# Attention layers with linear, grouped-query and gated variants plus expert feed-forwards

A Trainium2 kernel in raw Bass, and a series of changes to it. Each change is traced through the code, then its result is given.

The kernel loads all weights but the expert weights `ew` once and then runs a loop of 16 passes, one batch element per pass, in which the sync engine brings in `x` and `ew` and stores `ov`. The tensor engine issues the matmuls and transposes, and the scalar and vector engines evacuate PSUM and do the exponentials, norms, gating and elementwise work. `psum_plan` deals 174 named PSUM uses in turn over a ring of seven banks, and each bank has a full and a free semaphore: `take` and `give` stand on the tensor side, `full` and `free` on the reading side, and `evacuated` waits until a use has been read out. Many hand-offs of SBUF data use named semaphores through `done` and `wait`, with the expected count built from the pass number and `PER`. Inside the vector engine, `link` makes the engine wait on its own `dve_chain` before a dependent instruction.

## The inputs

The reference program's inputs, by name, type and shape:

~~~text
L0_attn_x: float32 [16, 256, 128]
L0_attn_Wqkv: float32 [128, 3072]
L0_attn_Wout: float32 [1024, 128]
L0_attn_bout: float32 [128]
L0_ffn_ln1_w: float32 [128]
L0_ffn_ln2_w: float32 [128]
L0_ffn_wqkv: float32 [192, 128]
L0_ffn_wo: float32 [128, 128]
L0_ffn_gate_w: float32 [8, 128]
L0_ffn_w13: float32 [8, 512, 128]
L0_ffn_w2: float32 [8, 128, 256]
L1_attn_Wq: float32 [128, 1024]
L1_attn_Wk: float32 [128, 1024]
L1_attn_Wv: float32 [128, 1024]
L1_attn_Wg: float32 [128, 1024]
L1_attn_bg: float32 [1024]
L1_attn_Wo: float32 [1024, 128]
L1_attn_ln1_w: float32 [128]
L1_attn_ln1_b: float32 [128]
L1_attn_ln2_w: float32 [128]
L1_attn_ln2_b: float32 [128]
L1_attn_W1: float32 [128, 512]
L1_attn_b1: float32 [512]
L1_attn_W2: float32 [512, 128]
L1_attn_b2: float32 [128]
L1_ffn_Wg: float32 [128, 8]
L1_ffn_bg: float32 [8]
L1_ffn_W1: float32 [8, 128, 512]
L1_ffn_b1: float32 [8, 512]
L1_ffn_W2: float32 [8, 512, 128]
L1_ffn_b2: float32 [8, 128]
~~~

## The kernel

This version passes the check below. Parts that the changes do not touch are left out, as marked.

~~~python
from contextlib import ExitStack
import concourse.bass as bass
import numpy as np
from concourse import mybir
B, N, D = 16, 256, 128
P = 128
NT = N // P
H, DH = 16, 64
NP = H // 2
INNER = H * DH
NHF, NKV, HD = 16, 4, 8
GR = NHF // NKV
E = 8
F0 = 256
F1 = 512
CH = 64
NC = N // CH
V1 = HD + 1
V0 = DH + 1
NEG = -3.0e38
RING = 7
def psum_plan():
    names = ["xT"]
    names += [f"q{j}" for j in range(4)]
    names += [f"k{t}{c}" for t in range(2) for c in range(2)]
    names += [f"v{t}{c}" for t in range(2) for c in range(2)]
    names += [f"rq{j}" for j in range(2)] + [f"rs{j}" for j in range(2)] + ["rk", "v9"]
    names += [f"kv{j}" for j in range(4)]
    names += [f"num{t}{j}" for t in range(2) for j in range(4)]
    names += [f"oT{t}{c}" for t in range(2) for c in range(2)]
    names += ["s0"]
    names += [f"sc{n}" for n in range(12)]
    names += [f"pT{n}" for n in range(12)]
    names += ["pv", "aT", "wo", "hT", "gate"]
    for e in range(E + 1):
        if e < E:
            names += [f"a{e}", f"b{e}"]
        if e:
            names += [f"y{e - 1}"]
    names += ["zT"]
    names += [f"lq{j}" for j in range(4)] + ["ssq"] + [f"lk{j}" for j in range(4)]
    names += [f"tk{t}{c}" for t in range(2) for c in range(2)]
    names += [f"z{t}{c}" for t in range(2) for c in range(2)]
    names += ["rqT"] + [f"rep{j}" for j in range(4)]
    names += [f"tv{t}{c}" for t in range(2) for c in range(2)]
    names += [f"d{t}{c}" for t in range(2) for c in range(2)]
    names += [f"s{t}{c}" for t in range(2) for c in range(2)]
    names += [f"te{t}{c}" for t in range(2) for c in range(2)]
    names += [f"la{j}" for j in range(4)]
    names += [f"st{n}{hh}" for n in range(NC - 1) for hh in range(2)]
    names += [f"o{j}" for j in range(4)]
    names += ["wo1", "gate1", "z2T", "ohT", "f0", "f1", "w2", "b2y"]
    for e in range(E + 1):
        if e < E:
            names += [f"h{e}0", f"h{e}1"]
        if e:
            names += [f"yy{e - 1}"]
    plan, uses = {}, [0] * RING
    for i, name in enumerate(names):
        bank = i % RING
        uses[bank] += 1
        plan[name] = (bank, uses[bank])
    return plan, uses
PLAN, USES = psum_plan()
PER = {'act_chain': 10, 'eq': 4, 'ek': 4, 'p_ready': 12, 'sq_done': 4, 'ks': 4, 'a_ready': 2, 'dec_half': 4, 'gelu_half': 2,
       'dve_chain': 108, 'q0_part': 3, 'k0_part': 3, 'ez_clamped': 2, 'at3_ready': 2, 'kd_part': 3, 'ew0_free': 4, 'ew1_free': 4}
def build(nc, A, out, debug=None):
    dt = mybir.dt
    f32, b16 = dt.float32, dt.bfloat16
    ALU, ACT, AX = mybir.AluOpType, mybir.ActivationFunctionType, mybir.AxisListType
    ctx = ExitStack()
    with ctx:
        def sb(name, shape, d=f32):
            return ctx.enter_context(nc.sbuf_tensor(name, shape, d))
        wqkv0 = sb("wqkv0", [P, 3 * INNER])
        wout0 = sb("wout0", [P, NP, D])
        boutb = sb("boutb", [P, D])
        wrope = sb("wrope", [P, 10, P])
# ... lines 79 to 118 left out
        small = sb("small", [P, 512])
        idx8 = sb("idx8", [P, NT, 8], dt.uint32)
        qt = sb("qt", [P, NP, N])
        big = sb("big", [P, 2 * INNER + NT * H * V0 + 2 * INNER])
        reg = sb("reg", [P, 12 * 512])
        kvb = sb("kvb", [P, NP, 2 * V0])
        pbd = sb("pbd", [P, NT, 2, NP, P])
        st = sb("st", [P, NC - 1, NP, P])
        cd = sb("cd", [P, NP, NC])
        rqT = sb("rqT_s", [H, N])
        ohT = sb("ohT_s", [E, N])
        aT = sb("aT_s", [P, N])
        v9 = sb("v9_s", [P, NT, NKV, V1])
        kr = sb("kr", [P, N])
        ao = sb("ao", [P, NT, D])
        print("sbuf left", nc.sbuf_bytes_remaining)
        k_tok = big[:, 0:2 * INNER].rearrange("p (t f) -> p t f", t=NT)
        v_tok = big[:, 2 * INNER:2 * INNER + NT * H * V0].rearrange("p (t h v) -> p t h v", t=NT, v=V0)
        o_tok = big[:, 2 * INNER + NT * H * V0:].rearrange("p (t f) -> p t f", t=NT)
        oT = big[:, 0:2 * INNER].rearrange("p (a n) -> p a n", a=NP)
        a_tok = o_tok
        pT = big[:, 0:12 * 512].rearrange("p (n k) -> p n k", n=12)
        e_q = reg[:, 0:2048].rearrange("p (a n) -> p a n", a=NP)
        e_k = reg[:, 2048:4096].rearrange("p (t f) -> p t f", t=NT)
        qr = qt[:, 0:4, :]
        qs = qt[:, 4:8, :]
        krs = sq[:, :, :].rearrange("p t d -> p (t d)")
        rp = reg[:, 4096:6144].rearrange("p (a n) -> p a n", a=8)
# ... lines 147 to 158 left out
        psum = ctx.enter_context(nc.psum_tensor("psum", [P, 8, 512], f32))
        sems, count = {}, {}
        def sem(name):
            if name not in sems:
                sems[name] = ctx.enter_context(nc.semaphore(name))
            return sems[name]
        for b in range(RING):
            sem(f"bank{b}_full"), sem(f"bank{b}_free")
        def done(ins, name, by=1):
            count[name] = count.get(name, 0) + 1
            assert by in (1, 16)
            ins.then_inc(sem(name), by)
        def bank(use):
            return psum[:, PLAN[use][0], :]
        it = {}
        def wait(eng, name, n=1, by=1):
            eng.wait_ge(sem(name), it[eng.engine] * (PER.get(name, 1) * by) + n * by)
        def full(eng, use):
            b, n = PLAN[use]
            eng.wait_ge(sem(f"bank{b}_full"), it[eng.engine] * USES[b] + n)
        def free(ins, use):
            ins.then_inc(sem(f"bank{PLAN[use][0]}_free"), 1)
        def take(pe, use):
            b, n = PLAN[use]
            pe.wait_ge(sem(f"bank{b}_free"), it[pe.engine] * USES[b] + n)
        def evacuated(eng, use):
            b, n = PLAN[use]
            eng.wait_ge(sem(f"bank{b}_free"), it[eng.engine] * USES[b] + n + 1)
        def give(ins, use):
            ins.then_inc(sem(f"bank{PLAN[use][0]}_full"), 1)
        def kd_b16(i):
            return reg[0:1, i * 512:(i + 1) * 512].bitcast(b16)
        blk = ctx.enter_context(nc.Block())
        NLOAD = [0]
        @blk.sync
        def _(sp):
            def load(dst, src):
                NLOAD[0] += 1
                sp.dma_start(dst, src).then_inc(sem("weights"), 16)
            load(wqkv0[:, :], A["wqkv0"])
            load(wrope[:, :, :], A["wrope"])
            load(ropec[:, :, :], A["ropec"])
            load(wv9[:, :], A["wv9"])
            load(wout0[:, :, :], A["wout0"])
            load(boutb[:, :], A["bout"].partition_broadcast(P))
            load(woT[:, :], A["woT"])
            load(gateT[:, :], A["gateT"])
            load(w13T[:, :, :], A["w13T"])
            load(w2T[:, :, :, :], A["w2T"])
            load(lqkvg[:, :], A["lqkvg"])
            load(lwo[:, :, :], A["lwo"])
            load(lw1[:, :], A["lw1"])
            load(lw2[:, :, :], A["lw2"])
            load(mg[:, :], A["mg"])
            load(mb2[:, :], A["mb2"])
            load(cols[:, :], A["cols"])
            load(bgb[:, :], A["bgm"].partition_broadcast(P))
            load(b2b[:, :], A["b2"].partition_broadcast(P))
            load(identb[:, :], A["identb"])
            load(cmask[:, :, :], A["cmask"])
            load(dmask[:, :, :], A["dmask"])
            load(ones3[:, :], A["ones3"])
            load(tri[:, :], A["tri"])
            load(strict[:, :], A["strict"])
            load(tri64[:, :], A["tri64"])
            load(ident[:, :], A["ident"])
            load(pairsel[:, :, :], A["pairsel"])
            load(headsel[:, :, :], A["headsel"])
            load(iota8[:, :], A["iota8"])
            load(big[0:1, 0:INNER], A["bg"])
            sp.wait_ge(sem("bg_split"), 1)
            for i in range(3):
                sp.dma_start(bg3[i:i + 1, :], kd_b16(i)).then_inc(sem("bg3_ready"), 16)
            with sp.Fori(0, B) as i:
                it[sp.engine] = i
                sp.wait_ge(sem("x_free"), i + 1)
                sp.dma_start(x[:, :, :], A["x"][i].rearrange("(t p) d -> p t d", p=P)).then_inc(sem("x_ready"), 16)
                for e in range(E):
                    sp.wait_ge(sem(f"ew{e % 2}_free"), i * (E // 2) + e // 2 + 1)
                    sp.dma_start(ew[:, e % 2, :], A["ew"][e]).then_inc(sem(f"ew{e % 2}_ready"), 16)
                wait(sp, "out_ready")
                sp.dma_start(out[i].rearrange("(t p) d -> p t d", p=P), ov[:, :, :]).then_inc(sem("stored"), 16)
            sp.wait_ge(sem("stored"), 16 * B)
        @blk.gpsimd
        def _(g):
            g.memset(kvb[:, :, :], 0.0).then_inc(sem("zeros"), 1)
            g.memset(st[:, :, :, :], 0.0).then_inc(sem("zeros"), 1)
            g.memset(pbd[:, :, :, :, :], 0.0).then_inc(sem("zeros"), 1)
            g.memset(v9[:, :, :, :], 1.0).then_inc(sem("zeros"), 1)
        @blk.tensor
        def _(pe):
            mm = nc.tensor.matmul
            def tr(dst, src, idn=None):
                k = src.shape[0]
                return nc.tensor.transpose(dst, src, ident[0:k, 0:k])
            for b in range(RING):
                pe.sem_inc(sem(f"bank{b}_free"), 1)
            pe.wait_ge(sem("weights"), 16 * NLOAD[0])
            pe.wait_ge(sem("bg3_ready"), 48)
            pe.wait_ge(sem("zeros"), 4)
            with pe.Fori(0, B) as i:
# ... lines 260 to 381 left out
                for t in range(NT):
                    last = mm(bank("gate")[:, t * E:(t + 1) * E], hT[:, t * P:(t + 1) * P], gateT[:, :], start=True, stop=True)
                give(last, "gate")
                for e in range(E + 1):
                    if e < E:
                        for name, off in (("a", 0), ("b", F0)):
                            take(pe, f"{name}{e}")
                            for c in range(2):
                                last = mm(bank(f"{name}{e}")[:, c * N:(c + 1) * N], w13T[:, e, off + c * P:off + (c + 1) * P], hT[:, :], start=True, stop=True)
                            give(last, f"{name}{e}")
                    if e:
# ... lines 393 to 407 left out
                for name, off in (("lq", 0), ("lk", INNER)):
                    for j in range(4):
                        take(pe, f"{name}{j}")
                        for a in range(2):
                            pr = 2 * j + a
                            last = mm(bank(f"{name}{j}")[:, a * N:(a + 1) * N], lqkvg[:, off + pr * P:off + (pr + 1) * P], zT, start=True, stop=True)
                        give(last, f"{name}{j}")
                    if name == "lq":
# ... lines 416 to 421 left out
                for name, off in (("tk", INNER), ("z", 3 * INNER)):
                    for t in range(NT):
                        for c in range(2):
                            use = f"{name}{t}{c}"
                            take(pe, use)
                            if name == "z":
                                mm(bank(use), ones3[:, :], bg3[:, c * 512:(c + 1) * 512], start=True, stop=False)
                            give(mm(bank(use), zT[:, t * P:(t + 1) * P], lqkvg[:, off + c * 512:off + (c + 1) * 512],
                                    start=(name != "z"), stop=True), use)
                wait(pe, "rq_ready")
                take(pe, "rqT")
# ... lines 433 to 436 left out
                for j in range(4):
                    take(pe, f"rep{j}")
                    for a in range(2):
                        last = mm(bank(f"rep{j}")[:, a * N:(a + 1) * N], headsel[:, 2 * j + a, :], rqT[:, :], start=True, stop=True)
                    give(last, f"rep{j}")
                for t in range(NT):
                    for c in range(2):
                        take(pe, f"tv{t}{c}")
                        give(mm(bank(f"tv{t}{c}"), zT[:, t * P:(t + 1) * P], lqkvg[:, 2 * INNER + c * 512:2 * INNER + (c + 1) * 512], start=True, stop=True), f"tv{t}{c}")
                for t in range(NT):
                    wait(pe, "at3_ready", t + 1)
                    for c in range(2):
                        take(pe, f"d{t}{c}")
                        mm(bank(f"d{t}{c}"), identb[:, :], dmask[:, :, :], start=True, stop=False)
                        give(mm(bank(f"d{t}{c}"), strict[:, :], at3[:, t, c::2, :], start=False, stop=True), f"d{t}{c}")
                evacuated(pe, "lk3")
                evacuated(pe, "rep3")
                for t in range(NT):
                    for c in range(2):
                        take(pe, f"s{t}{c}")
                        for ch in range(2):
                            for pr in range(NP):
                                cc = t * P + ch * CH
                                last = mm(bank(f"s{t}{c}")[ch * CH:(ch + 1) * CH, pr * CH:(pr + 1) * CH],
                                          kT[c * DH:(c + 1) * DH, pr, cc:cc + CH], qt[c * DH:(c + 1) * DH, pr, cc:cc + CH], start=True, stop=True)
                        give(last, f"s{t}{c}")
                for t in range(NT):
                    for c in range(2):
                        take(pe, f"te{t}{c}")
                        give(mm(bank(f"te{t}{c}"), strict[:, :], a_tok[:, t, c * 512:(c + 1) * 512], start=True, stop=True), f"te{t}{c}")
                for j in range(4):
                    take(pe, f"la{j}")
                    for a in range(2):
                        for t in range(NT):
                            last = mm(bank(f"la{j}")[:, a * N + t * P:a * N + (t + 1) * P], a_tok[:, t, (2 * j + a) * P:(2 * j + a + 1) * P], tri[:, :], start=True, stop=True)
                    give(last, f"la{j}")
                wait(pe, "kd_ready")
                evacuated(pe, "tv11")
                for n in range(NC - 1):
                    t, r0 = n // 2, (n % 2) * CH
                    for hh in range(2):
                        take(pe, f"st{n}{hh}")
                        for a in range(4):
                            pr = 4 * hh + a
                            last = mm(bank(f"st{n}{hh}")[:, a * P:(a + 1) * P], kd[r0:r0 + CH, t, pr * P:(pr + 1) * P],
                                      v_tok[r0:r0 + CH, t, 2 * pr:2 * pr + 2, 0:DH], start=True, stop=True)
                        give(last, f"st{n}{hh}")
                evacuated(pe, "s11")
                wait(pe, "qd_ready")
                evacuated(pe, "st21")
                for j in range(4):
                    take(pe, f"o{j}")
                    for a in range(2):
                        pr = 2 * j + a
                        for t in range(NT):
                            for c in range(2):
                                mm(bank(f"o{j}")[c * DH:(c + 1) * DH, a * N + t * P:a * N + (t + 1) * P],
                                   v_tok[:, t, 2 * pr + c, 0:DH], pbd[:, t, c, pr, :], start=True, stop=False)
                            for n in range(max(1, 2 * t), 2 * t + 2):
                                last = mm(bank(f"o{j}")[:, a * N + n * CH:a * N + (n + 1) * CH], st[:, n - 1, pr, :],
                                          el[:, pr, n * CH:(n + 1) * CH], start=False, stop=(n == 2 * t + 1))
                    give(last, f"o{j}")
                evacuated(pe, "o3")
# ... lines 500 to 505 left out
                for t in range(NT):
                    last = mm(bank("gate1")[:, t * E:(t + 1) * E], x1T[:, t * P:(t + 1) * P], mg[:, :], start=True, stop=True)
                give(last, "gate1")
                wait(pe, "z2_ready")
# ... lines 510 to 519 left out
                for j in range(2):
                    take(pe, f"f{j}")
                    for a in range(2):
                        last = mm(bank(f"f{j}")[:, a * N:(a + 1) * N], lw1[:, (2 * j + a) * P:(2 * j + a + 1) * P], hT[:, :], start=True, stop=True)
                    give(last, f"f{j}")
                evacuated(pe, "f1")
# ... lines 526 to 532 left out
                for t in range(NT):
                    last = mm(bank("b2y")[:, t * P:(t + 1) * P], ohT[:, t * P:(t + 1) * P], mb2[:, :], start=True, stop=True)
                give(last, "b2y")
                for e in range(E + 1):
# ... lines 537 to 552 left out
        @blk.scalar
        def _(act):
            af = nc.scalar.activation
            chain = [0]
            def link(ins):
                done(ins, "act_chain")
                chain[0] += 1
                wait(act, "act_chain", chain[0])
            def rstd(name, src, dst, scale, bias):
                wait(act, f"{name}_stat")
                link(af(dst, src, ACT.Ln, scale=scale, bias=bias))
                done(af(dst, dst, ACT.Exp, scale=-0.5), f"{name}_rstd")
            act.wait_ge(sem("weights"), 16 * NLOAD[0])
            with act.Fori(0, B) as i:
                it[act.engine] = i
# ... lines 568 to 611 left out
                for j in range(4):
                    full(act, f"lq{j}")
                    src = bank(f"lq{j}").rearrange("p (a n) -> p a n", a=2)
                    done(af(sqT[:, 2 * j:2 * j + 2, :], src, ACT.Square), "sq_done")
                    free(af(qt[:, 2 * j:2 * j + 2, :], src, ACT.Copy), f"lq{j}")
                for j in range(4):
                    full(act, f"lk{j}")
# ... lines 619 to 633 left out
                for t in range(NT):
                    wait(act, "ez_clamped", t + 1)
                    done(af(a_tok[:, t, :], a_tok[:, t, :], ACT.Ln, bias=1.0), "a_ready")
                for t in range(NT):
                    for c in range(2):
                        full(act, f"d{t}{c}")
                        for ch in range(2):
                            rows = slice(ch * CH, (ch + 1) * CH)
                            src = bank(f"d{t}{c}")[rows, :].rearrange("p (a n) -> p a n", a=NP)
                            ins = af(pbd[rows, t, c, :, ch * CH:(ch + 1) * CH], src, ACT.Exp, scale=-1.0 / DH)
                            if ch == 0:
                                done(ins, "dec_half")
# ... lines 646 to 669 left out
                            full(act, f"yy{e - 2}")
                        for a in range(2):
                            c = 2 * j + a
                            ins = af(r1[:, e % 2, c, :], bank(f"h{e}{j}")[:, a * N:(a + 1) * N], ACT.Relu,
                                     bias=cols[:, 8 + 4 * e + c:9 + 4 * e + c])
                        free(ins, f"h{e}{j}")
                evacuated(act, "yy7")
                done(af(sg[:, :, :], acc[:, :, :], ACT.Silu), "sg1_ready")
        @blk.vector
        def _(dve):
            v = nc.vector
            chain = [0]
            def link(ins):
                done(ins, "dve_chain")
                chain[0] += 1
                wait(dve, "dve_chain", chain[0])
            def stats(src, name):
                for t in range(NT):
                    link(v.bn_stats(small[:, 16 + 6 * t:22 + 6 * t], src[:, t, :]))
                for t in range(NT):
                    ins = v.bn_aggr(small[:, 2 * t:2 * t + 2], small[:, 16 + 6 * t:22 + 6 * t])
                    if t == 0:
                        link(ins)
                done(ins, f"{name}_stat")
                wait(dve, f"{name}_stat")
            def normed(dst, src, name, ready=None):
                stats(src, name)
                wait(dve, f"{name}_rstd")
                for t in range(NT):
                    ins = v.tensor_scalar(dst[:, t, :], src[:, t, :], small[:, 2 * t:2 * t + 1], small[:, 4 + t:5 + t], ALU.subtract, ALU.mult)
                    if t == NT - 1 and ready:
                        done(ins, ready)
                    else:
                        link(ins)
            def tok(ap):
                return ap.rearrange("p (t d) -> p t d", t=NT)
            dve.wait_ge(sem("weights"), 16 * NLOAD[0])
            ch0 = [0]
            def step(ins):
                ch0[0] += 1
                ins.then_inc(sem("setup_chain"), 1)
                dve.wait_ge(sem("setup_chain"), ch0[0])
# ... lines 712 to 719 left out
            dve.sem_inc(sem("x_free"), 1)
            dve.sem_inc(sem("ew0_free"), 1)
            dve.sem_inc(sem("ew1_free"), 1)
            with dve.Fori(0, B) as i:
                it[dve.engine] = i
                wait(dve, "x_ready", 1, 16)
                normed(xn, x, "ln0")
# ... lines 727 to 739 left out
                for j in range(4):
                    evacuated(dve, f"q{j}")
                    s = slice(2 * j, 2 * j + 2)
                    ins = v.scalar_tensor_tensor(out=qt[:, s, :], in0=e_q[:, s, :], scalar=1.0, in1=qt[:, s, :], op0=ALU.min, op1=ALU.add)
                    done(ins, "q0_ready" if j == 3 else "q0_part")
                for t in range(NT):
                    for c in range(2):
                        evacuated(dve, f"k{t}{c}")
                        s = slice(c * 512, (c + 1) * 512)
                        ins = v.scalar_tensor_tensor(out=k_tok[:, t, s], in0=e_k[:, t, s], scalar=1.0, in1=k_tok[:, t, s], op0=ALU.min, op1=ALU.add)
                        done(ins, "k0_ready" if 2 * t + c == 3 else "k0_part")
                for t in range(NT):
                    for c in range(2):
# ... lines 753 to 769 left out
                for j in range(4):
                    full(dve, f"kv{j}")
                    for c in range(2):
                        rows, cs = slice(c * DH, (c + 1) * DH), slice(c * V0, (c + 1) * V0)
                        src = bank(f"kv{j}").rearrange("p (a n) -> p a n", a=2)[rows, :, cs]
                        ins = v.tensor_copy(kvb[rows, 2 * j:2 * j + 2, cs], src)
                        if c == 0:
                            link(ins)
                    free(ins, f"kv{j}")
                for t in range(NT):
                    for j in range(4):
                        full(dve, f"num{t}{j}")
                        nm = bank(f"num{t}{j}").rearrange("p (a n) -> p a n", a=2)[:, :, 0:2 * V0].rearrange("p a (h v) -> p a h v", v=V0)
                        dn = small[:, 304 + 4 * (j % 2):308 + 4 * (j % 2)]
                        den = dn.rearrange("p (a h) -> p a h", a=2)
                        link(v.tensor_scalar(den, nm[:, :, :, DH], 1e-6, None, ALU.add))
                        link(v.reciprocal(dn, dn))
                        ot = o_tok[:, t, 256 * j:256 * (j + 1)].rearrange("p (a h v) -> p a h v", a=2, v=DH)
                        rb = dn.rearrange("p (a h o) -> p a h o", a=2, o=1).to_broadcast([P, 2, 2, DH])
                        free(v.tensor_tensor(ot, nm[:, :, :, 0:DH], rb, ALU.mult), f"num{t}{j}")
                done(v.tensor_tensor(qt[:, 0:4, :], rp[:, 0:4, :], rp[:, 4:8, :], ALU.add), "rope_ready")
                full(dve, "s0")
                free(v.tensor_tensor(s0[:, :, :], tok(bank("s0")[:, 0:N]), boutb[:, :].rearrange("p (o d) -> p o d", o=1).to_broadcast([P, NT, D]), ALU.add), "s0")
                for n in range(12):
                    hs = 4 if n < 4 else 2
                    full(dve, f"sc{n}")
                    sc = bank(f"sc{n}").rearrange("p (h k) -> p h k", h=hs)
                    nm = small[:, 320 + 4 * (n % 2):320 + 4 * (n % 2) + hs]
                    link(v.tensor_reduce(nm, sc, AX.X, ALU.max, negate=True))
                    nb = nm.rearrange("p (h o) -> p h o", o=1).to_broadcast([P, hs, 512 // hs])
                    if n == 0:
                        wait(dve, "rope_ready")
                    free(v.tensor_tensor(pp[:, n, :].rearrange("p (h k) -> p h k", h=hs), sc, nb, ALU.add), f"sc{n}")
                for n in range(1, 12, 2):
                    full(dve, f"pT{n}")
                    free(v.tensor_copy(pT[:, n, :], bank(f"pT{n}")), f"pT{n}")
                full(dve, "pv")
                pv = bank("pv")[:, 0:2 * NHF * V1].rearrange("p (h v) -> p h v", v=V1)
                link(v.reciprocal(small[:, 128:160].rearrange("p (h o) -> p h o", o=1), pv[:, :, HD:V1]))
                free(v.tensor_tensor(ao[:, :, :].rearrange("p t (h d) -> p (t h) d", d=HD), pv[:, :, 0:HD],
                                     small[:, 128:160].rearrange("p (h o) -> p h o", o=1).to_broadcast([P, 2 * NHF, HD]), ALU.mult), "pv")
                full(dve, "wo")
                free(v.tensor_tensor(x2[:, :, :], xn[:, :, :], tok(bank("wo")[:, 0:N]), ALU.add), "wo")
                wait(dve, "rms2_rstd")
                for t in range(NT):
                    ins = v.tensor_scalar(sq[:, t, :], x2[:, t, :], small[:, 12 + t:13 + t], None, ALU.mult)
                    if t == 0:
                        link(ins)
                done(ins, "h2_ready")
                full(dve, "gate")
                lg = small[:, 160:176].rearrange("p (t e) -> p t e", t=NT)
                free(v.tensor_copy(small[:, 160:176], bank("gate")[:, 0:NT * E]), "gate")
                evacuated(dve, "gate")
                m8 = small[:, 176:192].rearrange("p (t e) -> p t e", t=NT)
                for t in range(NT):
                    link(v.max(m8[:, t, :], lg[:, t, :]))
                for t in range(NT):
                    link(v.max_index(idx8[:, t, :], m8[:, t, :], lg[:, t, :]))
                done(v.tensor_tensor(small[:, 32:48].rearrange("p (t e) -> p t e", t=NT), lg, m8[:, :, 0:1].to_broadcast([P, NT, E]), ALU.subtract), "lg_ready")
                idf = small[:, 192:208].rearrange("p (t e) -> p t e", t=NT)
                link(v.tensor_copy(idf, idx8[:, :, :]))
                io = iota8[:, :].rearrange("p (o e) -> p o e", o=1).to_broadcast([P, NT, E])
                oh = small[:, 208:240].rearrange("p (k t e) -> p k t e", k=2, t=NT)
                for k in range(2):
                    link(v.tensor_tensor(oh[:, k, :, :], io, idf[:, :, k:k + 1].to_broadcast([P, NT, E]), ALU.is_equal))
                link(v.tensor_tensor(oh[:, 0, :, :], oh[:, 0, :, :], oh[:, 1, :, :], ALU.add))
                wait(dve, "eg_ready")
                gw = small[:, 240:256].rearrange("p (t e) -> p t e", t=NT)
                link(v.tensor_tensor(gw, small[:, 32:48].rearrange("p (t e) -> p t e", t=NT), oh[:, 0, :, :], ALU.mult))
                link(v.tensor_reduce(small[:, 56:58], gw, AX.X, ALU.add))
# ... lines 840 to 865 left out
                full(dve, "ssq")
                free(v.tensor_scalar(small[:, 64:96], bank("ssq")[:, 0:2 * H], 1e-24, None, ALU.max), "ssq")
                for t in range(NT):
                    for c in range(2):
# ... lines 870 to 872 left out
                link(v.tensor_reduce(small[:, 96:128], reg[:, 0:2048].rearrange("p (h d) -> p h d", d=DH), AX.X, ALU.add))
                done(v.tensor_scalar(small[:, 96:128], small[:, 96:128], 1e-24, None, ALU.max), "ssk_ready")
                for t in range(NT):
                    evacuated(dve, f"z{t}1")
                    done(v.tensor_scalar(a_tok[:, t, :], a_tok[:, t, :], 999999.0, None, ALU.min), "ez_clamped")
                full(dve, "rqT")
                free(v.tensor_copy(rqT[:, :], bank("rqT")[0:H, 0:N]), "rqT")
# ... lines 880 to 890 left out
                for t in range(NT):
# ... lines 892 to 894 left out
                    done(v.tensor_tensor(at3[:, t, :, :], am.rearrange("p (h o) -> p h o", o=1).to_broadcast([P, H, CH]),
                                         tri64[:, :].rearrange("p (o c) -> p o c", o=1).to_broadcast([P, H, CH]), ALU.mult), "at3_ready")
                for t in range(NT):
                    for c in range(2):
# ... lines 899 to 907 left out
                for t in range(NT):
                    for c in range(2):
                        evacuated(dve, f"te{t}{c}")
                        s = slice(c * 512, (c + 1) * 512)
                        ins = v.tensor_tensor(kd[:, t, s], kd[:, t, s], k_tok[:, t, s], ALU.mult)
                        done(ins, "kd_ready" if 2 * t + c == 3 else "kd_part")
                evacuated(dve, "la3")
                link(v.tensor_copy(cd[:, :, :], el[:, :, CH - 1::CH]))
                done(v.tensor_tensor(el[:, :, :], el[:, :, :], qt[:, :, :], ALU.mult), "qd_ready")
                for n in range(NC - 1):
                    for hh in range(2):
                        full(dve, f"st{n}{hh}")
                        ps = slice(4 * hh, 4 * hh + 4)
                        for c in range(2):
                            rows = slice(c * DH, (c + 1) * DH)
                            src = bank(f"st{n}{hh}").rearrange("p (a n) -> p a n", a=4)[rows, :, rows]
                            dst = st[rows, n, ps, rows]
                            if n == 0:
                                ins = v.tensor_copy(dst, src)
                            else:
                                link(v.tensor_tensor(dst, st[rows, n - 1, ps, rows], cd[rows, ps, n:n + 1].to_broadcast([DH, 4, DH]), ALU.mult))
                                ins = v.tensor_tensor(dst, dst, src, ALU.add)
                            if c == 0:
                                link(ins)
                        free(ins, f"st{n}{hh}")
                        evacuated(dve, f"st{n}{hh}")
                full(dve, "wo1")
                free(v.tensor_tensor(x2[:, :, :], xn[:, :, :], tok(bank("wo1")[:, 0:N]), ALU.add), "wo1")
                evacuated(dve, "wo1")
                normed(xr, x2, "ln2", "z2_ready")
                full(dve, "gate1")
                free(v.tensor_tensor(lg, bank("gate1")[:, 0:NT * E].rearrange("p (t e) -> p t e", t=NT),
                                     bgb[:, :].rearrange("p (o e) -> p o e", o=1).to_broadcast([P, NT, E]), ALU.add), "gate1")
                evacuated(dve, "gate1")
                for t in range(NT):
                    link(v.max(m8[:, t, :], lg[:, t, :]))
                for t in range(NT):
                    link(v.max_index(idx8[:, t, :], m8[:, t, :], lg[:, t, :]))
                link(v.tensor_copy(idf, idx8[:, :, :]))
                oh1 = small[:, 256:272].rearrange("p (t e) -> p t e", t=NT)
                done(v.tensor_tensor(oh1, io, idf[:, :, 0:1].to_broadcast([P, NT, E]), ALU.is_equal), "oh_ready")
                full(dve, "z2T")
                free(v.tensor_scalar(hT[:, :], bank("z2T")[:, 0:N], cols[:, 3:4], cols[:, 41:42], ALU.mult, ALU.add), "z2T")
                full(dve, "ohT")
                free(v.tensor_copy(ohT[:, :], bank("ohT")[0:E, 0:N]), "ohT")
                b2bb = b2b[:, :].rearrange("p (o d) -> p o d", o=1).to_broadcast([P, NT, D])
                link(v.tensor_tensor(x2[:, :, :], x2[:, :, :], b2bb, ALU.add))
                full(dve, "w2")
                free(v.tensor_tensor(x2[:, :, :], x2[:, :, :], tok(bank("w2")[:, 0:N]), ALU.add), "w2")
                full(dve, "b2y")
                free(v.tensor_copy(acc[:, :, :], tok(bank("b2y")[:, 0:N])), "b2y")
                evacuated(dve, "b2y")
                for e in range(E):
                    full(dve, f"yy{e}")
                    for t in range(NT):
                        ins = v.scalar_tensor_tensor(out=acc[:, t, :], in0=bank(f"yy{e}")[:, t * P:(t + 1) * P], scalar=oh1[:, t, e:e + 1],
                                                     in1=acc[:, t, :], op0=ALU.mult, op1=ALU.add)
                        if t == 0:
                            done(ins, f"ew{e % 2}_free")
                    free(ins, f"yy{e}")
                    evacuated(dve, f"yy{e}")
                wait(dve, "sg1_ready")
                link(v.tensor_tensor(x2[:, :, :], x2[:, :, :], sg[:, :, :], ALU.mult))
                dve.wait_ge(sem("stored"), i * 16)
                with_out = v.tensor_tensor(ov[:, :, :], x2[:, :, :], x1[:, :, :], ALU.add)
                done(with_out, "out_ready")
        bad = {k: n for k, n in count.items() if PER.get(k, 1) != n}
        print("sems", len(sems), bad)
        assert not bad
SHAPES = {}
def kernel(**inputs):
    import concourse.bacc as bacc
    from concourse.bass_utils import run_bass_kernel_spmd
    I = {k: np.asarray(v) for k, v in inputs.items()}
    ca = np.ascontiguousarray
    bf = mybir.dt.np(mybir.dt.bfloat16)
    def split_k(w):
        return ca(w.reshape(-1, P, w.shape[-1]).transpose(1, 0, 2))
    wq = I["L0_ffn_wqkv"]
    q = wq[:NHF * HD].reshape(NKV, GR, HD, D)
# ... lines 988 to 1012 left out
    cmask[:, 0] = np.tile(np.where(keep, 0, NEG), (1, 4))
    cmask[:, 1] = np.tile(np.concatenate([np.zeros((P, P)), np.where(keep, 0, NEG)], 1), (1, 2))
    dmask = np.tile(np.where(np.arange(CH)[None, :] < (r % CH)[:, None], -NEG, 0)[:, None, :], (1, 8, 1))
    h = np.arange(H)
    arrays = {
# ... lines 1018 to 1030 left out
        "iota8": np.tile(np.arange(E, dtype=np.float32), (P, 1)),
    }
    nc = bacc.Bacc("TRN2", target_bir_lowering=False, num_devices=1)
    feeds = {f"in_{n}": ca(a) for n, a in arrays.items()}
    A = {n: nc.dram_tensor(f"in_{n}", a.shape, mybir.dt.from_np(a.dtype), kind="ExternalInput").ap() for n, a in arrays.items()}
    out = nc.dram_tensor("out", (B, N, D), mybir.dt.float32, kind="ExternalOutput").ap()
    build(nc, A, out)
    r = run_bass_kernel_spmd(nc, [feeds], core_ids=[0])
    return r.results[0]["out"]
~~~

## The check

Each version is built for the chip and then run in the instruction-level simulator with its race detector on. The run must end, and the outputs must be finite and agree with the reference within bounds. A version can fail by a data race (a PSUM bank conflict among them), a semaphore race, a deadlock, NaN or inf, wrong values, a read of memory that it has not written, or a refusal by the build. The simulator fills memory that was never written with NaN and refuses most reads of bytes that still belong to an earlier tile.

## Change 1, to the kernel above

This one passes the check and is taken as given; a later change starts from it.

~~~diff
--- before.py
+++ after.py
@@ -178,6 +178,14 @@
             eng.wait_ge(sem(f"bank{b}_full"), it[eng.engine] * USES[b] + n)
         def free(ins, use):
             ins.then_inc(sem(f"bank{PLAN[use][0]}_free"), 1)
+        def free_value(eng, use, more=0):
+            b, n = PLAN[use]
+            return f"bank{b}_free", it[eng.engine] * USES[b] + n + more
+        def wait_apart(eng, *waits):
+            values = [(sem(name), eng.snap(value)) for name, value in waits]
+            eng.wait_ge(sem("weights"), 16)
+            for s, value in values:
+                eng.wait_ge(s, value)
         def take(pe, use):
             b, n = PLAN[use]
             pe.wait_ge(sem(f"bank{b}_free"), it[pe.engine] * USES[b] + n)
~~~

## Change 2, on top of change 1

This one passes the check and is taken as given; some later changes start from it.

~~~diff
--- before.py
+++ after.py
@@ -63,7 +63,7 @@
     return plan, uses
 PLAN, USES = psum_plan()
 PER = {'act_chain': 10, 'eq': 4, 'ek': 4, 'p_ready': 12, 'sq_done': 4, 'ks': 4, 'a_ready': 2, 'dec_half': 4, 'gelu_half': 2,
-       'dve_chain': 108, 'q0_part': 3, 'k0_part': 3, 'ez_clamped': 2, 'at3_ready': 2, 'kd_part': 3, 'ew0_free': 4, 'ew1_free': 4}
+       'dve_chain': 100, 'q0_part': 3, 'k0_part': 3, 'ez_clamped': 2, 'at3_ready': 2, 'kd_part': 3, 'ew0_free': 4, 'ew1_free': 4}
 def build(nc, A, out, debug=None):
     dt = mybir.dt
     f32, b16 = dt.float32, dt.bfloat16
@@ -131,7 +131,6 @@
         v9 = sb("v9_s", [P, NT, NKV, V1])
         kr = sb("kr", [P, N])
         ao = sb("ao", [P, NT, D])
-        print("sbuf left", nc.sbuf_bytes_remaining)
         k_tok = big[:, 0:2 * INNER].rearrange("p (t f) -> p t f", t=NT)
         v_tok = big[:, 2 * INNER:2 * INNER + NT * H * V0].rearrange("p (t h v) -> p t h v", t=NT, v=V0)
         o_tok = big[:, 2 * INNER + NT * H * V0:].rearrange("p (t f) -> p t f", t=NT)
@@ -687,17 +686,19 @@
         def _(dve):
             v = nc.vector
             chain = [0]
-            def link(ins):
+            def carry():
+                v.memset(small[:, 511:512], 0.0)
+            def link(ins, next_plain=False):
                 done(ins, "dve_chain")
                 chain[0] += 1
                 wait(dve, "dve_chain", chain[0])
+                if next_plain:
+                    carry()
             def stats(src, name):
                 for t in range(NT):
-                    link(v.bn_stats(small[:, 16 + 6 * t:22 + 6 * t], src[:, t, :]))
+                    link(v.bn_stats(small[:, 16 + 6 * t:22 + 6 * t], src[:, t, :]), t == NT - 1)
                 for t in range(NT):
                     ins = v.bn_aggr(small[:, 2 * t:2 * t + 2], small[:, 16 + 6 * t:22 + 6 * t])
-                    if t == 0:
-                        link(ins)
                 done(ins, f"{name}_stat")
                 wait(dve, f"{name}_stat")
             def normed(dst, src, name, ready=None):
@@ -828,11 +829,14 @@
                 lg = small[:, 160:176].rearrange("p (t e) -> p t e", t=NT)
                 free(v.tensor_copy(small[:, 160:176], bank("gate")[:, 0:NT * E]), "gate")
                 evacuated(dve, "gate")
+                carry()
                 m8 = small[:, 176:192].rearrange("p (t e) -> p t e", t=NT)
                 for t in range(NT):
-                    link(v.max(m8[:, t, :], lg[:, t, :]))
-                for t in range(NT):
-                    link(v.max_index(idx8[:, t, :], m8[:, t, :], lg[:, t, :]))
+                    ins = v.max(m8[:, t, :], lg[:, t, :])
+                link(ins, True)
+                for t in range(NT):
+                    ins = v.max_index(idx8[:, t, :], m8[:, t, :], lg[:, t, :])
+                link(ins)
                 done(v.tensor_tensor(small[:, 32:48].rearrange("p (t e) -> p t e", t=NT), lg, m8[:, :, 0:1].to_broadcast([P, NT, E]), ALU.subtract), "lg_ready")
                 idf = small[:, 192:208].rearrange("p (t e) -> p t e", t=NT)
                 link(v.tensor_copy(idf, idx8[:, :, :]))
@@ -947,10 +951,13 @@
                 free(v.tensor_tensor(lg, bank("gate1")[:, 0:NT * E].rearrange("p (t e) -> p t e", t=NT),
                                      bgb[:, :].rearrange("p (o e) -> p o e", o=1).to_broadcast([P, NT, E]), ALU.add), "gate1")
                 evacuated(dve, "gate1")
-                for t in range(NT):
-                    link(v.max(m8[:, t, :], lg[:, t, :]))
-                for t in range(NT):
-                    link(v.max_index(idx8[:, t, :], m8[:, t, :], lg[:, t, :]))
+                carry()
+                for t in range(NT):
+                    ins = v.max(m8[:, t, :], lg[:, t, :])
+                link(ins, True)
+                for t in range(NT):
+                    ins = v.max_index(idx8[:, t, :], m8[:, t, :], lg[:, t, :])
+                link(ins)
                 link(v.tensor_copy(idf, idx8[:, :, :]))
                 oh1 = small[:, 256:272].rearrange("p (t e) -> p t e", t=NT)
                 done(v.tensor_tensor(oh1, io, idf[:, :, 0:1].to_broadcast([P, NT, E]), ALU.is_equal), "oh_ready")
@@ -980,7 +987,6 @@
                 with_out = v.tensor_tensor(ov[:, :, :], x2[:, :, :], x1[:, :, :], ALU.add)
                 done(with_out, "out_ready")
         bad = {k: n for k, n in count.items() if PER.get(k, 1) != n}
-        print("sems", len(sems), bad)
         assert not bad
 SHAPES = {}
 def kernel(**inputs):
~~~

## Change 3, on top of change 2

~~~diff
--- before.py
+++ after.py
@@ -456,11 +456,9 @@
                         take(pe, f"d{t}{c}")
                         mm(bank(f"d{t}{c}"), identb[:, :], dmask[:, :, :], start=True, stop=False)
                         give(mm(bank(f"d{t}{c}"), strict[:, :], at3[:, t, c::2, :], start=False, stop=True), f"d{t}{c}")
-                evacuated(pe, "lk3")
-                evacuated(pe, "rep3")
-                for t in range(NT):
-                    for c in range(2):
-                        take(pe, f"s{t}{c}")
+                for t in range(NT):
+                    for c in range(2):
+                        wait_apart(pe, free_value(pe, f"s{t}{c}"), free_value(pe, "lk3", 1), free_value(pe, "rep3", 1))
                         for ch in range(2):
                             for pr in range(NP):
                                 cc = t * P + ch * CH
~~~

The change replaces the `take` and the two `evacuated` waits before the `s{t}{c}` matmuls with one `wait_apart` call per bank on three snapped counts. Two things are to be checked: whether the snapped counts equal those that `take` and `evacuated` waited for in every iteration, and whether the tensor engine has registers for every value that `eng.snap` holds.

`take` waits for `it[pe.engine] * USES[b] + n`, `evacuated` for one more, and `free_value` returns that sum plus `more`. Counting `names` from 0, `lk3` is 98 (bank 0, use 15), `rep3` is 111 (bank 6, use 16) and `s00` to `s11` are 120 to 123 (banks 1 to 4, use 18). `USES` is 25 for these banks and 24 for bank 6, so the counts are 25i+16, 24i+17 and 25i+18 on both sides. The snaps stand inside the `Fori` body and follow `i`.

The repeated waits add no new condition. The `take` of `z10` (bank 0, use 16) and that of `d10` (bank 6, use 17) stand earlier in the same stream with these counts, and `weights` has already been awaited to 16·31 before the loop.

One call's `values` has three entries, each last read in its closing loop, so three snapped counts are live beside `i`, not twelve. The more than fifty printed takes compute their counts from `i` too, and `bacc.Bacc` allocates the registers, so finished counts give theirs back.

Verdict: it passes the check.

Result: the version passed the check.

## Change 4, on top of change 2

~~~diff
--- before.py
+++ after.py
@@ -456,11 +456,9 @@
                         take(pe, f"d{t}{c}")
                         mm(bank(f"d{t}{c}"), identb[:, :], dmask[:, :, :], start=True, stop=False)
                         give(mm(bank(f"d{t}{c}"), strict[:, :], at3[:, t, c::2, :], start=False, stop=True), f"d{t}{c}")
-                evacuated(pe, "lk3")
-                evacuated(pe, "rep3")
-                for t in range(NT):
-                    for c in range(2):
-                        take(pe, f"s{t}{c}")
+                for t in range(NT):
+                    for c in range(2):
+                        wait_apart(pe, free_value(pe, f"s{t}{c}"), free_value(pe, "lk3", 1), free_value(pe, "rep3", 1))
                         for ch in range(2):
                             for pr in range(NP):
                                 cc = t * P + ch * CH
@@ -987,6 +985,7 @@
                 with_out = v.tensor_tensor(ov[:, :, :], x2[:, :, :], x1[:, :, :], ALU.add)
                 done(with_out, "out_ready")
         bad = {k: n for k, n in count.items() if PER.get(k, 1) != n}
+        print("sems", len(sems), bad)
         assert not bad
 SHAPES = {}
 def kernel(**inputs):
~~~

The change moves the bank, `lk3` and `rep3` waits of the `s{t}{c}` matmuls into a `wait_apart` call per bank and prints the semaphore count at the end of `build`. Two things are to be checked: whether the registers that `eng.snap` takes across the four calls fit the tensor engine, and whether each call still orders its matmuls after the evacuation of `lk3` and `rep3`.

Each `wait_apart` call snaps three values into the local list `values`, and its last loop, `eng.wait_ge(s, value)`, is their only reader. The next call snaps its own three after that loop. Four calls make twelve snaps per pass, but three are live together, beside the loop value `i`. `bacc.Bacc` allocates registers for the whole stream, in which more than fifty printed takes already need a count computed from `i`; a count whose wait has been issued holds nothing.

`lk3` is position 98 of the plan: bank 0, use 15 of 25. `rep3` is position 111: bank 6, use 16 of 24. Every call waits on `bank0_free` for 25i+16 and on `bank6_free` for 24i+17. Each bank starts at 1, so these values are reached only with the frees of `lk3` and `rep3` in this pass. The waits stand before the call's sixteen matmuls in the tensor queue.

The bank's own wait keeps the count of `take`, 25i+18. The print reads `sems` and `bad` while the kernel is built and emits no instruction.

Verdict: it passes the check.

Result: the version passed the check.

## Change 5, on top of change 2

~~~diff
--- before.py
+++ after.py
@@ -456,11 +456,9 @@
                         take(pe, f"d{t}{c}")
                         mm(bank(f"d{t}{c}"), identb[:, :], dmask[:, :, :], start=True, stop=False)
                         give(mm(bank(f"d{t}{c}"), strict[:, :], at3[:, t, c::2, :], start=False, stop=True), f"d{t}{c}")
-                evacuated(pe, "lk3")
-                evacuated(pe, "rep3")
-                for t in range(NT):
-                    for c in range(2):
-                        take(pe, f"s{t}{c}")
+                for t in range(NT):
+                    for c in range(2):
+                        wait_apart(pe, free_value(pe, f"s{t}{c}"), free_value(pe, "lk3", 1), free_value(pe, "rep3", 1))
                         for ch in range(2):
                             for pr in range(NP):
                                 cc = t * P + ch * CH
@@ -803,7 +801,7 @@
                     hs = 4 if n < 4 else 2
                     full(dve, f"sc{n}")
                     sc = bank(f"sc{n}").rearrange("p (h k) -> p h k", h=hs)
-                    nm = small[:, 320 + 4 * (n % 2):320 + 4 * (n % 2) + hs]
+                    nm = small[:, 52:52 + hs]
                     link(v.tensor_reduce(nm, sc, AX.X, ALU.max, negate=True))
                     nb = nm.rearrange("p (h o) -> p h o", o=1).to_broadcast([P, hs, 512 // hs])
                     if n == 0:
~~~

The change gives each `s{t}{c}` bank a `wait_apart` call in place of `take` and `evacuated`, and puts `nm` of every `sc{n}` step in `small[:, 52:52 + hs]`. Two things are to be checked: whether `wait_apart` waits for the same counts within the tensor engine's registers, and whether every `tensor_reduce` write of `nm` is ordered against all other accesses of those columns.

For the `s{t}{c}` matmuls, `free_value` repeats the sums of `take` and `evacuated`: 25i+18 on banks 1 to 4, 25i+16 for `lk3` in bank 0, 24i+17 for `rep3` in bank 6. Three snapped values are live per call. The tensor side waits for the same counts.

On the vector engine, step 0 writes `small[:, 52:56]` with `tensor_reduce`, and `link` waits for it. The `tensor_tensor` then reads these columns through `nb` and only increments `bank1_free`, since `sc0` is in bank 1. The engine's next wait is `full(dve, f"sc{n}")` for `sc1`: `bank2_full` at 25i+6, a count the tensor engine raises by `give`. The `take` of `sc1` needs bank 2 free of `num13`; the next `take` of the bank of `sc0` is that of `sc7`.

So when step 1's `tensor_reduce` writes columns 52 to 55 again, the newest vector instruction known complete is step 0's reduce, one before the reader. The Trainium skill's page "VectorE: DVE Perf Modes" calls the pause between vector instructions a start-to-start gap, not a fence. The write races with the read of `nm`.

Verdict: it fails with a data race.

Result: the version failed with a data race.

~~~text
RaceCondition: Single-core race (core 0)
WRITE(small) without proper synchronization with prior op READ(small) which is DVE instruction #76, but this WRITE is only synchronized with DVE instructions through #75.
Prior Instruction I-1882 : DVE TensorTensor wait:S[rope_ready]>=R[DVE_tmp_1671] out=[dt.float32@reg_set:[[6144, 128], [1, 512]]] in=[dt.float32@psum_set+512:[[4096, 128], [1, 512]], dt.float32@small_set+52:[[512, 128], [1, 4], [0, 128]]] op=AluOpType.add  update:S[bank1_free]++1
Current Instruction I-1884 : DVE TensorReduce wait:S[bank2_full]>=R[DVE_tmp_1872] out=[dt.float32@small_set+52:[[512, 128], [1, 4]]] in=[dt.float32@psum_set+1024:[[4096, 128], [128, 4], [1, 128]]] op=AluOpType.max axis=AxisListType.X negate=True  update:S[dve_chain]++1
~~~

## Change 6, on top of change 2

~~~diff
--- before.py
+++ after.py
@@ -131,6 +131,7 @@
         v9 = sb("v9_s", [P, NT, NKV, V1])
         kr = sb("kr", [P, N])
         ao = sb("ao", [P, NT, D])
+        print("sbuf left", nc.sbuf_bytes_remaining)
         k_tok = big[:, 0:2 * INNER].rearrange("p (t f) -> p t f", t=NT)
         v_tok = big[:, 2 * INNER:2 * INNER + NT * H * V0].rearrange("p (t h v) -> p t h v", t=NT, v=V0)
         o_tok = big[:, 2 * INNER + NT * H * V0:].rearrange("p (t f) -> p t f", t=NT)
@@ -456,11 +457,9 @@
                         take(pe, f"d{t}{c}")
                         mm(bank(f"d{t}{c}"), identb[:, :], dmask[:, :, :], start=True, stop=False)
                         give(mm(bank(f"d{t}{c}"), strict[:, :], at3[:, t, c::2, :], start=False, stop=True), f"d{t}{c}")
-                evacuated(pe, "lk3")
-                evacuated(pe, "rep3")
-                for t in range(NT):
-                    for c in range(2):
-                        take(pe, f"s{t}{c}")
+                for t in range(NT):
+                    for c in range(2):
+                        wait_apart(pe, free_value(pe, f"s{t}{c}"), free_value(pe, "lk3", 1), free_value(pe, "rep3", 1))
                         for ch in range(2):
                             for pr in range(NP):
                                 cc = t * P + ch * CH
~~~

The change prints the remaining SBUF bytes during `build` and replaces `take` and `evacuated` before the `s{t}{c}` matmuls with a `wait_apart` call per bank. Two things are to be checked: whether `free_value` yields for `s{t}{c}`, `lk3` and `rep3` the counts that the removed waits used, and whether the values snapped in the four calls fit the tensor engine's registers.

`free_value` takes `(b, n)` from `PLAN` and returns `it[eng.engine] * USES[b] + n + more`. With `more` at 0 this is the sum in `take`; with 1 it is the sum in `evacuated`. Positions 120 to 123 of the plan put the four `s{t}{c}` uses in banks 1 to 4 as use 18, so each waits for 25i+18. `lk3` gives `bank0_free` at 25i+16 and `rep3` gives `bank6_free` at 24i+17, the counts of the removed lines.

Now the last two are checked before each of the four banks. A wait for at least a count already reached passes at once, and the earlier takes of `z10` and `d10` need these same two counts. The wait on `weights` for 16 lies below the 496 awaited before the loop.

A call's three snaps are read by its own closing loop and by nothing later, so twelve snaps per pass occupy three registers at a time beside `i`, with allocation left to `bacc.Bacc`. The print reads `nc.sbuf_bytes_remaining` during `build` and adds nothing to any stream.

Verdict: it passes the check.

Result: the version passed the check.

## Change 7, to the kernel above

~~~diff
--- before.py
+++ after.py
@@ -794,7 +794,7 @@
                     hs = 4 if n < 4 else 2
                     full(dve, f"sc{n}")
                     sc = bank(f"sc{n}").rearrange("p (h k) -> p h k", h=hs)
-                    nm = small[:, 320 + 4 * (n % 2):320 + 4 * (n % 2) + hs]
+                    nm = small[:, 52:52 + hs]
                     link(v.tensor_reduce(nm, sc, AX.X, ALU.max, negate=True))
                     nb = nm.rearrange("p (h o) -> p h o", o=1).to_broadcast([P, hs, 512 // hs])
                     if n == 0:
~~~

The change places the negated row maxima `nm` of all twelve `sc{n}` steps in `small[:, 52:52 + hs]` instead of two alternating column groups from 320. Two things are to be checked: whether each `tensor_reduce` write of `nm` is ordered after the previous step's `tensor_tensor` read of it, and whether nothing else needs columns 52 to 55 of `small` while these steps run.

Each step issues a `tensor_reduce` into `nm`, waits for it through `link`, and issues a `tensor_tensor` that reads `nm` as `nb`. That reader's only increment, by `free`, goes to the free semaphore of its bank. `sc0` is position 36 of the plan, bank 1; `sc1` is position 37, bank 2, use 6.

After the reader of step 0, the vector engine's next wait is `full(dve, f"sc{n}")` for `sc1`, which asks `bank2_full` for 25i+6. That count comes from the tensor engine, whose `take` of `sc1` needs bank 2 back from `num13`. The `take` that needs the `bank1_free` of `sc0` is that of `sc7`. Thus step 1's `tensor_reduce` writes columns 52 to 55 while the last vector instruction known complete is step 0's reduce, not the `tensor_tensor` after it. By the Trainium skill's page "VectorE: DVE Perf Modes", the gap between two vector instructions is no fence.

The other place closes as far as the printed lines show: the neighbours, `small[:, 32:48]` and `small[:, 56:58]`, do not overlap. The steps collide with each other, a write after an unordered read of `small`.

Verdict: it fails with a data race.

Result: the version failed with a data race.

~~~text
RaceCondition: Single-core race (core 0)
WRITE(small) without proper synchronization with prior op READ(small) which is DVE instruction #75, but this WRITE is only synchronized with DVE instructions through #74.
Prior Instruction I-1874 : DVE TensorTensor wait:S[rope_ready]>=R[DVE_tmp_1663] out=[dt.float32@reg_set:[[6144, 128], [1, 512]]] in=[dt.float32@psum_set+512:[[4096, 128], [1, 512]], dt.float32@small_set+52:[[512, 128], [1, 4], [0, 128]]] op=AluOpType.add  update:S[bank1_free]++1
Current Instruction I-1876 : DVE TensorReduce wait:S[bank2_full]>=R[DVE_tmp_1864] out=[dt.float32@small_set+52:[[512, 128], [1, 4]]] in=[dt.float32@psum_set+1024:[[4096, 128], [128, 4], [1, 128]]] op=AluOpType.max axis=AxisListType.X negate=True  update:S[dve_chain]++1
~~~
